# Pacing of the indirect row gathers on the GpSimd queue in the shared edge phase

A Trainium2 kernel in raw Bass, reviewed for correctness before it was run.

## The reference

~~~python
import numpy as np
import jax
import jax.numpy as jnp
def _softmax(x, axis=-1):
    return jax.nn.softmax(x, axis=axis)
def _gelu(x):
    return jax.nn.gelu(x, approximate=True)
def _silu(x):
    return jax.nn.silu(x)
def _sigmoid(x):
    return jax.nn.sigmoid(x)
def _layernorm(x, axis=-1, eps=1e-05):
    m = jnp.mean(x, axis=axis, keepdims=True)
    v = jnp.var(x, axis=axis, keepdims=True)
    return (x - m) / jnp.sqrt(v + eps)
def _scatter_add(tgt, idx, src, axis=0):
    return tgt.at[idx].add(src)
def _segment_sum(src, seg, n):
    return jax.ops.segment_sum(src, seg, n)
kernel_name = 'mk_gnn_ffn_d2_gnn_r16_b53278'
def setup_inputs(seed: int=0):
    np.random.seed(seed)
    _w = jnp.asarray
    def _rec_inputs():
        import jax
        import jax.numpy as jnp
        _gk = jax.random.key(seed)
        x = -0.0003713 + 1 * jax.random.normal(jax.random.fold_in(_gk, 1), (3125, 256), jnp.float32)
        _s = jax.random.randint(jax.random.fold_in(_gk, 2), (25000,), 0, 3125, jnp.int32)
        _d = jax.random.randint(jax.random.fold_in(_gk, 3), (25000,), 0, 3125, jnp.int32)
        _loop = jnp.arange(3125, dtype=jnp.int32)
        src = jnp.concatenate([_s, _d, _loop])
        dst = jnp.concatenate([_d, _s, _loop])
        _o = jnp.argsort(dst, stable=True)
        src = src[_o]
        dst = dst[_o]
        edge_type_200 = jax.random.randint(jax.random.fold_in(_gk, 13), (53125,), 0, 200, jnp.int32)
        edge_weight = jax.random.uniform(jax.random.fold_in(_gk, 14), (53125,), jnp.float32, 0.0, 0.999998)
        return (x, src, dst, edge_type_200, edge_weight)
    x, src, dst, edge_type_200, edge_weight = _rec_inputs()
    def _L0_gnn_setup():
        import jax, jax.numpy as jnp
        import numpy as np
        N_NODES = 3125
        N_EDGES = 50000
        H, D_IN, D_OUT = (4, 256, 64)
        key = jax.random.key(seed)
        ks = jax.random.split(key, 7)
        x = jax.random.normal(ks[0], (N_NODES, D_IN), dtype=jnp.float32)
        idx = jax.random.randint(ks[1], (2, N_EDGES), 0, N_NODES, dtype=jnp.int32)
        elem = jax.random.uniform(ks[2], (N_EDGES,), dtype=jnp.float32)
        Ws = jax.random.normal(ks[3], (H, D_IN, D_OUT), dtype=jnp.float32) * 0.05
        bs = jax.random.normal(ks[4], (H, D_OUT), dtype=jnp.float32) * 0.05
        aw = jax.random.normal(ks[5], (H, 2 * D_OUT + 1), dtype=jnp.float32) * 0.05
        ab = jax.random.normal(ks[6], (H,), dtype=jnp.float32) * 0.05
        return {'x': x, 'idx': idx, 'elem': elem, 'Ws': Ws, 'bs': bs, 'aw': aw, 'ab': ab}
    _L0_gnn_all = _L0_gnn_setup()
    _L0_gnn_in = {k: v for k, v in _L0_gnn_all.items() if k in ('Ws', 'bs', 'aw', 'ab')}
    del _L0_gnn_all
    def _L0_ffn_setup():
        import jax, jax.numpy as jnp
        import numpy as np
        D_MODEL = 256
        N_EXPERTS = 16
        HIDDEN = 512
        SCALE = 0.02
        key = jax.random.key(seed)
        ks = jax.random.split(key, 5)
        x = jax.random.normal(ks[0], (4, 512, D_MODEL), dtype=jnp.float32)
        gate_w = jax.random.normal(ks[1], (D_MODEL, N_EXPERTS), dtype=jnp.float32) * SCALE
        gate_b = jnp.zeros((N_EXPERTS,), dtype=jnp.float32)
        w1 = jax.random.normal(ks[2], (N_EXPERTS, D_MODEL, HIDDEN), dtype=jnp.float32) * SCALE
        w2 = jax.random.normal(ks[3], (N_EXPERTS, D_MODEL, HIDDEN), dtype=jnp.float32) * SCALE
        w3 = jax.random.normal(ks[4], (N_EXPERTS, HIDDEN, D_MODEL), dtype=jnp.float32) * SCALE
        return {'x': x, 'gate_w': gate_w, 'gate_b': gate_b, 'w1': w1, 'w2': w2, 'w3': w3}
    _L0_ffn_all = _L0_ffn_setup()
    _L0_ffn_in = {k: v for k, v in _L0_ffn_all.items() if k in ('gate_w', 'gate_b', 'w1', 'w2', 'w3')}
    del _L0_ffn_all
    def _L1_gnn_setup():
        import jax, jax.numpy as jnp
        import numpy as np
        N, D, E, R = (3125, 256, 40000, 200)
        if __name__ == '__main__':
            out = reference(**setup_inputs())
            print(out.shape, out.dtype)
        key = jax.random.key(seed)
        ks = jax.random.split(key, 12)
        def xavier(k, shape, gain=np.sqrt(2.0)):
            fan_in, fan_out = (shape[0], shape[1])
            bound = gain * np.sqrt(6.0 / (fan_in + fan_out))
            return jax.random.uniform(k, shape, jnp.float32, -bound, bound)
        return {'h': jax.random.normal(ks[0], (N, D), jnp.float32), 'rel_emb': jax.random.normal(ks[1], (R, D), jnp.float32) * 0.1, 'weight_neighbor': xavier(ks[2], (D, D)), 'a': xavier(ks[3], (3 * D, 1)), 'W3': xavier(ks[4], (3 * D, 3 * D)), 'loop_weight': xavier(ks[5], (D, D)), 'evolve_loop_weight': xavier(ks[6], (D, D)), 'src': jax.random.randint(ks[7], (E,), 0, N, jnp.int32), 'dst': jax.random.randint(ks[8], (E,), 0, N, jnp.int32), 'etype': jax.random.randint(ks[9], (E,), 0, R, jnp.int32)}
    _L1_gnn_all = _L1_gnn_setup()
    _L1_gnn_in = {k: v for k, v in _L1_gnn_all.items() if k in ('rel_emb', 'weight_neighbor', 'a', 'W3', 'loop_weight', 'evolve_loop_weight')}
    del _L1_gnn_all
    def _L1_ffn_setup():
        import jax, jax.numpy as jnp
        import numpy as np
        B, S, D = (8, 256, 256)
        H = 4 * D
        CAPACITY = 0.5
        key = jax.random.key(seed)
        ks = jax.random.split(key, 6)
        x = jax.random.normal(ks[0], (B, S, D), dtype=jnp.float32)
        attention_mask = jnp.zeros((B, 1, 1, S), dtype=jnp.float32)
        wr = jax.random.normal(ks[1], (D, 1), dtype=jnp.float32) * 0.02
        br = jnp.zeros((1,), dtype=jnp.float32)
        w1 = jax.random.normal(ks[2], (D, H), dtype=jnp.float32) * 0.02
        b1 = jnp.zeros((H,), dtype=jnp.float32)
        w2 = jax.random.normal(ks[3], (H, D), dtype=jnp.float32) * 0.02
        b2 = jnp.zeros((D,), dtype=jnp.float32)
        return {'x': x, 'attention_mask': attention_mask, 'wr': wr, 'br': br, 'w1': w1, 'b1': b1, 'w2': w2, 'b2': b2}
    _L1_ffn_all = _L1_ffn_setup()
    _L1_ffn_in = {k: v for k, v in _L1_ffn_all.items() if k in ('attention_mask', 'wr', 'br', 'w1', 'b1', 'w2', 'b2')}
    del _L1_ffn_all
    return {'x': x, 'src': src, 'dst': dst, 'edge_type_200': edge_type_200, 'edge_weight': edge_weight, 'L0_gnn_Ws': _L0_gnn_in['Ws'], 'L0_gnn_bs': _L0_gnn_in['bs'], 'L0_gnn_aw': _L0_gnn_in['aw'], 'L0_gnn_ab': _L0_gnn_in['ab'], 'L0_ffn_gate_w': _L0_ffn_in['gate_w'], 'L0_ffn_gate_b': _L0_ffn_in['gate_b'], 'L0_ffn_w1': _L0_ffn_in['w1'], 'L0_ffn_w2': _L0_ffn_in['w2'], 'L0_ffn_w3': _L0_ffn_in['w3'], 'L1_gnn_rel_emb': _L1_gnn_in['rel_emb'], 'L1_gnn_weight_neighbor': _L1_gnn_in['weight_neighbor'], 'L1_gnn_a': _L1_gnn_in['a'], 'L1_gnn_W3': _L1_gnn_in['W3'], 'L1_gnn_loop_weight': _L1_gnn_in['loop_weight'], 'L1_gnn_evolve_loop_weight': _L1_gnn_in['evolve_loop_weight'], 'L1_ffn_attention_mask': _L1_ffn_in['attention_mask'], 'L1_ffn_wr': _L1_ffn_in['wr'], 'L1_ffn_br': _L1_ffn_in['br'], 'L1_ffn_w1': _L1_ffn_in['w1'], 'L1_ffn_b1': _L1_ffn_in['b1'], 'L1_ffn_w2': _L1_ffn_in['w2'], 'L1_ffn_b2': _L1_ffn_in['b2']}
def reference(x, src, dst, edge_type_200, edge_weight, L0_gnn_Ws, L0_gnn_bs, L0_gnn_aw, L0_gnn_ab, L0_ffn_gate_w, L0_ffn_gate_b, L0_ffn_w1, L0_ffn_w2, L0_ffn_w3, L1_gnn_rel_emb, L1_gnn_weight_neighbor, L1_gnn_a, L1_gnn_W3, L1_gnn_loop_weight, L1_gnn_evolve_loop_weight, L1_ffn_attention_mask, L1_ffn_wr, L1_ffn_br, L1_ffn_w1, L1_ffn_b1, L1_ffn_w2, L1_ffn_b2):
    import jax
    import jax.numpy as jnp
    def _L0_gnn_ref(x, idx, elem, Ws, bs, aw, ab):
        import jax, jax.numpy as jnp
        import numpy as np
        N_NODES = 3125
        N_EDGES = 50000
        H, D_IN, D_OUT = (4, 256, 64)
        N = x.shape[0]
        O = Ws.shape[-1]
        feats = jnp.einsum('nd,hdo->hno', x, Ws) + bs[:, None, :]
        aw_src, aw_dst, aw_e = (aw[:, :O], aw[:, O:2 * O], aw[:, 2 * O])
        a_s = jnp.einsum('hno,ho->hn', feats, aw_src)
        a_d = jnp.einsum('hno,ho->hn', feats, aw_dst)
        src, dst = (idx[0], idx[1])
        score = a_s[:, src] + a_d[:, dst] + aw_e[:, None] * elem[None, :] + ab[:, None]
        w = jnp.exp(-jax.nn.relu(score / 20.0))
        dst_f = feats[:, dst]
        seg = lambda vals: jax.ops.segment_sum(vals, src, num_segments=N)
        pooled = jax.vmap(lambda wi, fi: seg(wi[:, None] * fi))(w, dst_f)
        row_sum = jax.vmap(lambda wi: seg(wi))(w)
        out = pooled / row_sum[:, :, None]
        return jnp.transpose(out, (1, 0, 2)).reshape(N, H * O)
    def _L0_ffn_ref(x, gate_w, gate_b, w1, w2, w3):
        import jax, jax.numpy as jnp
        import numpy as np
        D_MODEL = 256
        N_EXPERTS = 16
        HIDDEN = 512
        SCALE = 0.02
        n_experts = w1.shape[0]
        logits = jnp.einsum('bsd,de->bse', x, gate_w) + gate_b
        probs = jax.nn.softmax(logits, axis=-1)
        top_probs, top_idx = jax.lax.top_k(probs, 2)
        top_probs = top_probs / jnp.sum(top_probs, axis=-1, keepdims=True)
        dispatch = jnp.sum(jax.nn.one_hot(top_idx, n_experts, dtype=x.dtype) * top_probs[..., None], axis=-2)
        h1 = jnp.einsum('bsd,edh->bseh', x, w1)
        h2 = jnp.einsum('bsd,edh->bseh', x, w2)
        hidden = jax.nn.silu(h1) * h2
        expert_out = jnp.einsum('bseh,eho->bseo', hidden, w3)
        return jnp.einsum('bseo,bse->bso', expert_out, dispatch)
    def _L1_gnn_ref(h, rel_emb, weight_neighbor, a, W3, loop_weight, evolve_loop_weight, src, dst, etype):
        import jax, jax.numpy as jnp
        import numpy as np
        N, D, E, R = (3125, 256, 40000, 200)
        if __name__ == '__main__':
            out = reference(**setup_inputs())
            print(out.shape, out.dtype)
        n, d = h.shape
        e = src.shape[0]
        in_deg = jax.ops.segment_sum(jnp.ones((e,), h.dtype), dst, num_segments=n)
        loop_message = jnp.where((in_deg > 0)[:, None], h @ loop_weight, h @ evolve_loop_weight)
        W = (W3 @ a)[:, 0]
        w_src, w_dst, w_rel = (W[:d], W[d:2 * d], W[2 * d:])
        rel_e = rel_emb[etype]
        score = h[src] @ w_src + h[dst] @ w_dst + rel_e @ w_rel
        alpha = jnp.exp(jax.nn.leaky_relu(score))[:, None]
        alpha = alpha / jnp.sum(alpha, axis=1, keepdims=True)
        msg = (h[src] + rel_e) @ weight_neighbor * alpha
        agg = jax.ops.segment_sum(msg, dst, num_segments=n)
        node_repr = jax.nn.relu(agg) + loop_message
        return node_repr
    def _L1_ffn_ref(x, attention_mask, wr, br, w1, b1, w2, b2):
        import jax, jax.numpy as jnp
        import numpy as np
        B, S, D = (8, 256, 256)
        H = 4 * D
        CAPACITY = 0.5
        b, s, d = x.shape
        weights = (jnp.einsum('bsd,do->bso', x, wr) + br)[..., 0]
        k = max(1, int(CAPACITY * s))
        kk = k - 1 if k > 1 else 1
        _, idx = jax.lax.top_k(weights, k)
        sel_idx = idx[:, :kk]
        sel = jnp.take_along_axis(x, sel_idx[:, :, None], axis=1)
        h = jax.nn.gelu(jnp.einsum('bkd,dh->bkh', sel, w1) + b1)
        y = jnp.einsum('bkh,hd->bkd', h, w2) + b2
        w_sel = jnp.take_along_axis(weights, sel_idx, axis=1)
        y = y * w_sel[..., None]
        batch_idx = jnp.arange(b)[:, None]
        processed = jnp.zeros_like(x).at[batch_idx, sel_idx].set(y)
        return processed + x
    edge_index = jnp.stack([src, dst])
    x = x + _L0_gnn_ref(_layernorm(x, axis=-1), edge_index, edge_weight, L0_gnn_Ws, L0_gnn_bs, L0_gnn_aw, L0_gnn_ab)
    x = x + _L0_ffn_ref(_layernorm(x, axis=-1)[None], L0_ffn_gate_w, L0_ffn_gate_b, L0_ffn_w1, L0_ffn_w2, L0_ffn_w3)[0]
    x = x + _L1_gnn_ref(_layernorm(x, axis=-1), L1_gnn_rel_emb, L1_gnn_weight_neighbor, L1_gnn_a, L1_gnn_W3, L1_gnn_loop_weight, L1_gnn_evolve_loop_weight, src, dst, edge_type_200)
    x = x + _L1_ffn_ref(_layernorm(x, axis=-1)[None], L1_ffn_attention_mask, L1_ffn_wr, L1_ffn_br, L1_ffn_w1, L1_ffn_b1, L1_ffn_w2, L1_ffn_b2)[0]
    return x
_drawn_inputs = setup_inputs
def setup_inputs(seed=0):
    import zlib
    import numpy as np
    out = dict(_drawn_inputs(seed))
    spreads = {'L0_ffn_gate_b': (0.0, 0.711), 'L1_ffn_b1': (0.0, 0.8), 'L1_ffn_b2': (0.0, 0.8)}
    factors = {'edge_weight': 8.0,
     'L0_gnn_aw': 8.0,
     'L0_gnn_ab': 8.0,
     'L0_ffn_gate_w': 3.64,
     'L0_ffn_w1': 3.353,
     'L0_ffn_w2': 3.306,
     'L0_ffn_w3': 3.303,
     'L1_ffn_wr': 8.0,
     'L1_ffn_w1': 8.0,
     'L1_ffn_w2': 8.0}
    for name, (base, spread) in spreads.items():
        noise = np.random.default_rng([zlib.crc32(name.encode()), seed]).standard_normal(out[name].shape)
        drawn = base * np.exp(spread * noise) if base else spread * noise
        out[name] = jnp.asarray(drawn.astype(out[name].dtype))
    for name, factor in factors.items():
        out[name] = (out[name] * factor).astype(out[name].dtype)
    return out
~~~

## The kernel before

This version passed the check below.

Parts that the change does not touch are left out, as marked.

~~~python
from contextlib import ExitStack
import numpy as np
import concourse.bass as bass
from concourse import mybir
F32 = mybir.dt.float32
I32 = mybir.dt.int32
BF16 = mybir.dt.bfloat16
ALU = mybir.AluOpType
ACT = mybir.ActivationFunctionType
AX = mybir.AxisListType
P = 128
DEPTH = 4
TPG = 4
TPUS = (1, 1)
class Chain:
    def __init__(self, eng, sem):
        self.eng, self.sem, self.n, self.i, self.per = eng, sem, 0, None, 0
    def value(self):
        return self.n if self.i is None else self.i * self.per + (self.n - self.start * self.per)
    def link(self, ins):
        ins.then_inc(self.sem, 1)
        self.n += 1
# ... lines 23 to 28 left out
def build(nc, a, out):
    N, D = a["x"].shape
    E = a["src"].shape[0]
    NT = -(-N // P)
    LAST = N - (NT - 1) * P
    EP = next(p for p in range(P, 0, -1) if E % p == 0)
    EC = E // EP
    H, _, O = a["L0_gnn_Ws"].shape
    R = a["L1_gnn_rel_emb"].shape[0]
    NE, _, FH = a["L0_ffn_w1"].shape
    FF = a["L1_ffn_w1"].shape[1]
    KD = D // P
    MT = (2 * N + NE * (P - 1)) // P
# ... lines 42 to 47 left out
    CH = 5
    NCH = NT // CH
    SELECTED = max(1, N // 2) - 1
    assert NT % CH == 0 and D == 2 * P and H * O == D and R > P
    ctx = ExitStack()
    def dram(name, shape, dt):
        return nc.dram_tensor(name, shape, dt).ap()
# ... lines 55 to 58 left out
    def sb(name, shape, dt=F32, c=ctx):
        return c.enter_context(nc.sbuf_tensor(name, shape, dt))
    def ps(name, shape, c):
        return c.enter_context(nc.psum_tensor(name, shape, F32))
    phase_sems = []
    def sem(name):
        phase_sems.append(nc.alloc_semaphore(name=name))
# ... lines 66 to 70 left out
    X = sb("X", [P, NT, D])
# ... lines 72 to 88 left out
    turn = {e: ctx.enter_context(nc.semaphore(f"turn_{e}")) for e in ("pool", "dve", "act", "sp", "pe")}
    def hold(eng, name):
        eng.sem_inc(turn[name], 1)
    def ring(G, depth):
# ... lines 93 to 108 left out
        def locate(s, dyn, shift):
            if dyn is None:
                g = s + shift
                return None if g < 0 or g >= G else (g, g // depth, g % depth)
            q, r = dyn
            return q * depth + (r + shift), q + (r + shift) // depth, (r + shift) % depth
        def back(eng, s, g, n, per=1, extra=0):
            if not isinstance(g, int) or g - n >= 0:
                eng.wait_ge(s, (g - n + 1) * per + extra)
        return pipeline, locate, back
# ... lines 119 to 137 left out
    class Dense:
# ... lines 139 to 147 left out
        LINKS = 7
# ... lines 149 to 159 left out
        def inverse(self, dve, link, i, t0, n):
            at = bass.ds(t0, n)
            dve.wait_ge(self.std, i + 1)
            hold(dve, "dve")
            link(nc.vector.reciprocal(norm_of[:, 3, at], norm_of[:, 2, at]))
        def moments(self, dve, link, i, t0, n):
# ... lines 166 to 171 left out
        def scalar_std(self, act, i, t0, n):
            act.wait_ge(self.spread, i + 1)
            hold(act, "act")
            var = norm_of[:, 2, bass.ds(t0, n)]
            nc.scalar.activation(var, var, ACT.Sqrt, bias=eps[:, :], scale=1.0 / D).then_inc(self.std, 1)
# ... lines 177 to 180 left out
        def norm(self, dve, at):
            t, q, r = at
            self.back(dve, self.turned, t, CH)
            if self.leaving and (not isinstance(t, int) or t >= CH):
                dve.wait_ge(self.leaving[r], q * 16)
            self.normalised(self.xn[:, r, :], t).then_inc(self.normed, 1)
        def scaled(self, act, at):
            t, q, r = at
            self.back(act, self.turned, t, CH)
            if self.leaving and (not isinstance(t, int) or t >= CH):
                act.wait_ge(self.leaving[r], q * 16)
            nc.scalar.activation(self.xn[:, r, :], X[:, bass.ds(t, 1), :].rearrange("p a d -> p (a d)"), ACT.Identity,
# ... lines 193 to 293 left out
    CB = 25
    NBLK = EC // CB
    NB = NT + 1
    CK = 8
    PIECE = 4096
    COLS = 4 * CK
    ROWS = -(-(EP * CB + NT * 2 * (CK - 1)) // COLS)
    SROWS = ROWS + -ROWS % 16
    KC = COLS // CK
    TILES = 4 * P
    CHUNKS = TILES * P // CK
    assert E == EP * EC and EC % CB == 0 and N < PIECE and ROWS <= P and NBLK * NB <= 512
    UNITS = [(E + NT * (u * P - 1)) // (u * P) for u in TPUS]
    GROUPS = [-(-n * u // TPG) for n, u in zip(UNITS, TPUS)]
    ST = [g * TPG for g in GROUPS]
    UNITS_L = [s // u for s, u in zip(ST, TPUS)]
    FIELDS = (2, 2)
    KINDS = (1, 2)
    assert max(ST) <= TILES
    NUM = 10 * NBLK * NB + NBLK * KC * NB
# ... lines 314 to 318 left out
    COPIES = (2, 1)
# ... lines 320 to 329 left out
    def span(flat, at, n, *shape):
        names = " ".join("abcd"[:len(shape)])
        return flat[0:shape[0] if n is None else n, at:at + int(np.prod(shape))]\
            .rearrange(f"p ({names}) -> p {names}", **dict(zip("abcd", shape)))
    ACT_HOTS = 3 * CB // 5
    FIRST_HOT = 3
# ... lines 336 to 689 left out
    with ExitStack() as c:
# ... lines 691 to 732 left out
        with nc.Block() as block:
# ... lines 734 to 802 left out
            def _(dve):
# ... lines 804 to 816 left out
                es.starts(link, work, psS[:, 0, :], psS[:, 1, :])
                es.select(link, 0, 1, chosen)
                def attention(part, off):
                    aw = awb[:, :, part * O:(part + 1) * O]
                    for j in range(KD):
                        link(v.tensor_tensor(awprod[:, :, :], wcat[:, j, 0:D].rearrange("p (h o) -> p h o", h=H),
                                             aw, ALU.mult))
                        link(v.tensor_reduce(wcat[:, j, D + off:D + off + H], awprod[:, :, :], AX.X, ALU.add))
                    link(v.tensor_tensor(awprod[:, :, :], biasrow[:, 0:D].rearrange("p (h o) -> p h o", h=H),
                                         aw, ALU.mult))
                    return v.tensor_reduce(biasrow[:, D + off:D + off + H], awprod[:, :, :], AX.X, ALU.add)
                for k in range(NBLK):
                    es.mark(dve, link, k, rows, cols, moved)
                    if k == 0:
                        es.select(link, 1, 2, chosen)
                    if k == 1:
                        es.units(link, work)
                        es.chunks(link, work)
                    if k % 2 == 1 and k + 2 < NBLK:
                        es.select(link, k + 2, 2, chosen)
                    if k == 3:
                        es.unit_starts(link, work)
                    if k == 5:
                        es.keep_units(dve, psS[:, 0, :])
                        dve.wait_ge(wloaded, 16 * (KD + 2))
                    if k in (7, 9):
                        attention(*((1, 0) if k == 7 else (0, H))).then_inc(wready, 1)
                    if k == 11:
                        es1.buckets(link, keyi, keyb1, raw[:, 1, :])
                    if k == 13:
                        es1.pack(link, keyi, raw[:, 1, :], raw[:, 0, :])
                        link(v.tensor_copy(es1.field[:, :, 1], raw[:, 2, :]))
                dve.wait_ge(xloaded, 32)
                link(halves(0, NT))
                dn.moments(dve, link, 0, 0, NT)
                def features(at):
                    t, q, r = at
                    if not isinstance(t, int) or t >= CH:
                        dve.wait_ge(fstored[r], q * 16)
                    v.tensor_tensor(frow[:, r, :], dn.psF[:, r % 2, 0:A0], biasrow[:, 0:A0], ALU.add)\
                        .then_inc(fready, 1)
                    v.tensor_tensor(own_f[0][:, 0, bass.ds(t, 1), :].rearrange("p a h -> p (a h)"),
                                    dn.psF[:, r % 2, A0:W0], biasrow[:, A0:W0], ALU.add).then_inc(dn.used, 1)
                    if isinstance(t, int) and t == NT - 4:
                        es.merge(dve, (lines[:, :, :], lines_b))
                    if isinstance(t, int) and t == NT - 2:
                        es.number_rows(dve, link, lines, rowi[:, :, :], rowb)
                dn.run_dve(dve, features)
                dve.wait_ge(dn.used, NT)
                split_own(link, 0)
                es.unpack(dve, link, banks, seg[0][:, :], other[0][:, :], (weight0[:, :],))
            @block.scalar
            def _(act):
                act.wait_ge(consts, 16)
                ready_table(act, ACT.Sqrt)
                act.wait_ge(blank_set, 2)
                for k in range(NBLK):
                    if FIRST_HOT <= k + 1 < NBLK:
                        es.row_hots(act, k + 1, rows)
                    es.take(act, k, psS[:, 2 - k % 2, :], block0)
                    if k >= 1:
                        es.keep_turned(act, k - 1, psS[:, 3, :], ordered)
                es.keep_turned(act, NBLK - 1, psS[:, 3, :], ordered)
                dn.run_act(act)
            @block.tensor
            def _(pe):
                pe.wait_ge(consts, 16)
                pe.wait_ge(es.totals, 1)
                es.count(pe, psS[:, 0, :], psS[:, 1, :])
                for k in range(NBLK):
                    es.place_turned(pe, k, rows, moved, psS[:, 2 - k % 2, :])
                    if k >= 1:
                        es.turn_block(pe, k - 1, psS[:, 3, :], block0)
                    if k == 3:
                        es.turn_units(pe, psS[:, 0, :])
                es.turn_block(pe, NBLK - 1, psS[:, 3, :], block0)
                pe.wait_ge(wready, 2)
                dn.run_pe(pe, wcat)
                es.turn(pe, lines, banks)
    end_phase()
    def edge_phase(l, c, table, width, accw, acc, heads, post):
        tag = f"e{l}_"
        tpu = TPUS[l]
        units = TPG // tpu
        rows = sb(tag + "rows", [P, DEPTH, TPG, width + (R // 2 if l else 0)], c=c)
        gidx = sb(tag + "gidx", [P, DEPTH, TPG], I32, c=c)
        kinds = KINDS[l]
        oh = sb(tag + "oh", [P, DEPTH, TPG, P], BF16 if l else F32, c=c)
        erow = sb(tag + "edge_row", [P, DEPTH, TPG, kinds, P], BF16, c=c)
        ohR = sb(tag + "relation_hot", [P, 2, 2, TPG, P], BF16, c=c) if l else None
        ohT = sb(tag + "ohT", [P, 2, TPG, P], BF16, c=c)
        off_row = sb(tag + "off_row", [P, TPG, P], BF16, c=c) if l else None
        psA = ps(tag + "psA", [P, 2, 512], c)
        sc = sb(tag + "sc", [P, 2, TPG, heads], c=c) if l else \
            psA[:, :, 256:256 + TPG * heads].rearrange("p b (t h) -> p b t h", t=TPG)
        psO = ps(tag + "psO", [P, 4, 512], c)
        names = ("oh_ready", "ohT_ready", "ohR_ready", "off_ready", "own_e", "own_used", "score", "weight", "payload",
                 "summed", "added", "gidx_ready", "counted", "table_done", "acc_zero", "weight_kept")
        S = {n: sem(tag + n) for n in names}
        terms = heads * 3
        seen = sb(tag + "own_of_unit", [P, terms, UNITS_L[l]], BF16, c=c)
        ownT = sb(tag + "own_turned", [NT, terms, P], BF16, c=c)
        at_tile = sb(tag + "at_tile", [NT, UNITS_L[l]], BF16, c=c)
        own_turned, own_placed, own_spread, own_kept, tile_marked = (
            sem(tag + n) for n in ("own_turned", "own_placed", "own_spread", "own_kept", "tile_marked"))
        fetched = [sem(tag + f"rows_landed{r}") for r in range(DEPTH)]
        row_landed = [sem(tag + f"edge_row_landed{r}") for r in range(DEPTH)]
        chain = sem(tag + "chain")
        pipeline, locate, back = ring(GROUPS[l], DEPTH)
        with nc.Block() as block:
            @block.sync
            def _(sp):
                if post.get("sync"):
                    post["sync"](sp, S)
                else:
                    sp.wait_ge(S["acc_zero"], 2)
                def step(s, dyn):
                    at = locate(s, dyn, 0)
                    if at is None:
                        return
                    g, q, r = at
                    back(sp, S["ohT_ready"], g, DEPTH)
                    if l:
                        back(sp, S["ohR_ready"], g, DEPTH)
                    sp.dma_start(erow[:, r, :, :, :].rearrange("p t k e -> p (t k e)"),
                                 seg_d[l][bass.ds(g * TPG, TPG), :].rearrange("t w -> (t w)").partition_broadcast(P))\
                        .then_inc(row_landed[r], 16)
                pipeline(sp, 0, 0, step, post.get("sync_besides", ()))
            @block.gpsimd
            def _(pool):
                nc.gpsimd.memset(acc[:, NT // 2:, :], 0.0).then_inc(S["acc_zero"], 1)
                def step(s, dyn):
                    at = locate(s, dyn, 0)
                    if at is None:
                        return
                    g, q, r = at
                    back(pool, S["summed"], g, DEPTH)
                    pool.wait_ge(S["gidx_ready"], g + 1)
                    hold(pool, "pool")
                    for t in range(TPG):
                        pool.indirect_dma_start(
                            out=rows[:, r, t, 0:width], out_offset=None, in_=table,
                            in_offset=bass.IndirectOffsetOnAxis(ap=gidx[:, r, t:t + 1], axis=0))\
                            .then_inc(fetched[r], 16)
                pipeline(pool, 0, 0, step)
            @block.vector
            def _(dve):
                v = nc.vector
                v.memset(acc[:, 0:NT // 2, :], 0.0).then_inc(S["acc_zero"], 1)
                link = Chain(dve, chain).link
                v.tensor_scalar(at_tile[:, :], unit_tile[l][0:NT, 0:UNITS_L[l]], unumber[0:NT, 0:1], None, ALU.is_equal)\
                    .then_inc(tile_marked, 1)
                per = min(4, terms)
                for k in range(terms // per):
                    dve.wait_ge(own_turned, k + 1)
                    v.tensor_copy(ownT[:, k * per:(k + 1) * per, :],
                                  psO[0:NT, k, 0:per * P].rearrange("p (k n) -> p k n", n=P)).then_inc(own_placed, 1)
                for k in range(terms):
                    dve.wait_ge(own_spread, k + 1)
                    v.tensor_copy(seen[:, k, :], psO[:, 3 if k % 2 else k // 2 % 3, 0:UNITS_L[l]])\
                        .then_inc(own_kept, 1)
                dve.wait_ge(S["acc_zero"], 2)
                if post.get("bulk"):
                    post["bulk"](dve, S, link)
                def onehots(at):
                    g, q, r = at
                    dve.wait_ge(row_landed[r], q * 16 + 16)
                    back(dve, S["own_e"], g, 2)
                    hold(dve, "dve")
                    if l:
                        for k, n in ((0, P), (1, R - P)):
                            ins = v.tensor_scalar(ohR[0:n, r % 2, k, :, :], erow[0:n, r, :, 1, :],
                                                  unumber[0:n, k:k + 1], None, ALU.is_equal)
                        ins.then_inc(S["ohR_ready"], 1)
                    else:
                        v.tensor_scalar(ohT[:, r % 2, :, :], erow[:, r, :, 0, :], unumber[:, 0:1], None, ALU.is_equal)\
                            .then_inc(S["ohT_ready"], 1)
                    if l:
                        back(dve, S["summed"], g, DEPTH)
                        hold(dve, "dve")
                def tiles_of(at):
                    g, q, r = at
                    hold(dve, "dve")
                    return nc.values_load_multi_w_load_instructions(
                        unit_tile[l][0:1, bass.ds(g * units, units)], engines=[mybir.EngineType.DVE], min_val=0,
                        max_val=NT - 1, skip_runtime_bounds_check_because="starts counted up to a unit, less one")[1]
                def add(at, tiles, j):
                    g, q, r = at
                    if j == 0:
                        dve.wait_ge(S["summed"], g + 1)
                    if not (isinstance(g, int) and g == 0 and j == 0):
                        dve.wait_ge(S["added"], g * units + j)
                    d = acc[:, bass.ds(tiles[j], 1), :].rearrange("p a w -> p (a w)")
                    v.tensor_tensor(d, d, psO[:, units * (r % (4 // units)) + j, 0:accw], ALU.add).then_inc(S["added"], 1)
                def step(s, dyn):
                    nxt, now, last = (locate(s, dyn, d) for d in (2, 0, -2))
                    if last is not None:
                        tiles = tiles_of(last)
                    for j, score in enumerate(post["score"]):
                        if now is not None:
                            score(dve, v, now, rows, psA, sc, S, fetched)
                        if last is not None and j < units:
                            add(last, tiles, j)
                    if now is not None:
                        for payload in post["payload"]:
                            payload(dve, v, now, rows, psA, sc, oh, S)
                    if nxt is not None:
                        onehots(nxt)
                    if s == GROUPS[l] and post.get("dve_after"):
                        post["dve_after"](dve)
                pipeline(dve, 2, 2, step, post.get("dve_besides", ()))
            @block.scalar
            def _(act):
                def indices(at):
                    g, q, r = at
                    if not isinstance(g, int) or g >= DEPTH:
                        act.wait_ge(fetched[r], q * (16 * TPG))
                        hold(act, "act")
                    nc.scalar.activation(gidx[:, r, :], other[l][:, bass.ds(g * TPG, TPG)], ACT.Copy)\
                        .then_inc(S["gidx_ready"], 1)
                def turned_hots(at):
                    g, q, r = at
                    act.wait_ge(row_landed[r], q * 16 + 16)
                    act.wait_ge(S["ohT_ready"], g)
                    nc.scalar.activation(off_row[:, :, :], erow[:, r, :, 0, :], ACT.Abs, scale=-1.0, bias=unumber[:, 0:1])\
                        .then_inc(S["off_ready"], 1)
                    back(act, S["own_e"], g, 2)
                    act.wait_ge(S["off_ready"], g + 1)
                    nc.scalar.activation(ohT[:, r % 2, :, :], off_row[:, :, :], ACT.Relu, scale=-1.0, bias=ones[:, 0:1])\
                        .then_inc(S["ohT_ready"], 1)
                def step(s, dyn):
                    soon, nxt, now = (locate(s, dyn, d) for d in (3, 2, 0))
                    if now is not None:
                        post["exp"](act, now, rows, psA, sc, S)
                    if soon is not None:
                        indices(soon)
                    if nxt is not None:
                        if l:
                            turned_hots(nxt)
                        post["counts"](act, nxt, rows, oh, S)
                pipeline(act, 3, 0, step, post.get("act_besides", ()))
            @block.tensor
            def _(pe):
                per = min(4, terms)
                for k in range(terms):
                    ins = pe.matmul(psO[0:NT, k // per, k % per * P:(k % per + 1) * P],
                                    own[l][:, :, :, :].rearrange("p t h j -> p t (h j)")[:, :, k], ident_b[:, :],
                                    start=True, stop=True)
                    if k % per == per - 1:
                        ins.then_inc(own_turned, 1)
                pe.wait_ge(tile_marked, 1)
                pe.wait_ge(own_placed, terms // per)
                for k in range(terms):
                    if k >= 2:
                        pe.wait_ge(own_kept, k - 1)
                    pe.matmul(psO[:, 3 if k % 2 else k // 2 % 3, 0:UNITS_L[l]], ownT[:, k, :], at_tile[:, :],
                              start=True, stop=True).then_inc(own_spread, 1)
                pe.wait_ge(own_kept, terms)
                def step(s, dyn):
                    nxt, last = (locate(s, dyn, d) for d in (1, -1))
                    if nxt is not None:
                        g, q, r = nxt
                        pe.wait_ge(S["ohT_ready"], g + 1)
                        if l:
                            pe.wait_ge(S["ohR_ready"], g + 1)
                        back(pe, S["own_used"], g, 2)
                        if post.get("spread"):
                            back(pe, S["payload"], g, 2)
                        hold(pe, "pe")
                        for t in range(TPG):
                            out = psA[:, r % 2, t * 3 * heads:(t + 1) * 3 * heads]
                            ins = pe.matmul(out, ohT[:, r % 2, t, :], seen[:, :, bass.ds(g * units + t // tpu, 1)]
                                            .rearrange("p k a -> p (k a)"), start=True, stop=(l == 0))
                            if l:
                                pe.matmul(out, ohR[:, r % 2, 0, t, :], relcol[:, 0, :], start=False, stop=False)
                                ins = pe.matmul(out, ohR[0:R - P, r % 2, 1, t, :], relcol[0:R - P, 1, :], start=False,
                                                stop=True)
                        ins.then_inc(S["own_e"], 1)
                    if last is not None:
                        g, q, r = last
                        pe.wait_ge(S["payload"], g + 1)
# ... lines 1098 to 1109 left out
    with ExitStack() as c2:
        acc0 = sb("acc0", [P, NT, A0], c=c2)
        with ExitStack() as c:
# ... lines 1113 to 1120 left out
            def l0_bulk(dve, S, link):
# ... lines 1122 to 1129 left out
                link(v.tensor_tensor(edge_term[:, :, :], edge_term[:, :, :],
                                     abb[:, :].unsqueeze(1).to_broadcast(full), ALU.add))
            def l0_own(dve, v, at, rows, psA, sc, S, fetched):
                g, q, r = at
                dve.wait_ge(S["own_e"], g + 1)
                v.tensor_reduce(sc[:, r % 2, :, :], psA[:, r % 2, 0:TPG * H * 3]
                                .rearrange("p (t h j) -> p t h j", t=TPG, h=H), AX.X, ALU.add).then_inc(S["own_used"], 1)
            def l0_edge(dve, v, at, rows, psA, sc, S, fetched):
                g, q, r = at
                s = sc[:, r % 2, :, :]
                dve.wait_ge(S["own_used"], g + 1)
                v.tensor_tensor(s, s, edge_term[:, bass.ds(g * TPG, TPG), :], ALU.add).then_inc(own_summed, 1)
            def l0_pair(dve, v, at, rows, psA, sc, S, fetched):
                g, q, r = at
                s = sc[:, r % 2, :, :]
                dve.wait_ge(own_summed, g + 1)
                dve.wait_ge(fetched[r], q * (16 * TPG) + 16 * TPG)
                v.tensor_tensor(s, s, rows[:, r, :, D:D + H], ALU.add).then_inc(s_score, 1)
            def l0_clamp(dve, v, at, rows, psA, sc, S, fetched):
                g, q, r = at
                s = sc[:, r % 2, :, :]
# ... lines 1151 to 1162 left out
            def l0_hot(act, at, rows, oh, S):
                g, q, r = at
                act.wait_ge(S["oh_ready"], g)
                hold(act, "act")
                for t in range(TPG):
                    ins = nc.scalar.activation(apart[:, t, :], iota[:, 0:P], ACT.Abs, scale=-1.0,
                                               bias=seg[0][:, bass.ds(g * TPG + t, 1)])
                ins.then_inc(spaced, 1)
                if not isinstance(g, int) or g >= DEPTH:
                    act.wait_ge(S["summed"], g - (DEPTH - 1))
                act.wait_ge(spaced, g + 1)
# ... lines 1174 to 1183 left out
            HOT_TURNS, RUN_TURNS = NB // 2, NBLK // 2 + 1
# ... lines 1185 to 1201 left out
            def l1_w3_sums(q, r):
                if r % 2 == 0:
                    j = (q - (HOT_TURNS + RUN_TURNS)) * 2 + r // 2
                    nc.vector.wait_ge(w3_loaded, 64)
                    hold(nc.vector, "dve")
                    row = w3r[:, bass.ds(j, 1), :].rearrange("p a n -> p (a n)")
                    nc.vector.scalar_tensor_tensor(row, row, 1.0, arow[:, :], ALU.mult, ALU.mult,
                                                   accum_out=wcol[:, bass.ds(j, 1)])
            def l1_hot(q, r):
                if r % 2 == 0:
                    b = (q - 1) * 2 + r // 2
                    hold(nc.vector, "dve")
                    nc.vector.tensor_scalar(es1.hot[:, :, bass.ds(b, 1), :].rearrange("p k a c -> p k (a c)"),
                                            keyb1[:, :].rearrange("p (k c) -> p k c", c=CB),
                                            iota[0:EP, bass.ds(b, 1)], None, ALU.is_equal).then_inc(bucket_marked, 1)
            def l1_runs(q, r):
                n = NB * CB
                if r % 2 == 0:
                    k = (q - (1 + HOT_TURNS)) * 2 + r // 2
                    nc.vector.wait_ge(bucket_marked, NB)
                    hold(nc.vector, "dve")
                    at = bass.ds(k * n, n)
                    nc.vector.tensor_tensor_scan(flat_run[0:EP, at], flat_hot[0:EP, at], nothing,
# ... lines 1225 to 1237 left out
        with ExitStack() as c:
            XN = sb("XN", [P, NT, D], c=c)
# ... lines 1240 to 1274 left out
            LEAD = CH + 3
# ... lines 1276 to 1460 left out
            with ExitStack() as cc:
# ... lines 1462 to 1490 left out
                S = {n: sem("m_" + n) for n in names}
# ... lines 1492 to 1510 left out
                with nc.Block() as block:
                    @block.sync
                    def _(sp):
                        def step(s, dyn):
                            t, q, r = locate(s, dyn, 0)
                            back(sp, S["h2"], t, WD)
                            hold(sp, "sp")
                            e = sp.value_load(texp[0:1, bass.ds(t, 1)], min_val=0, max_val=NE - 1)
                            for w, d in ((w1s, a["L0_ffn_w1"]), (w2s, a["L0_ffn_w2"]), (w3s, a["L0_ffn_w3"])):
# ... lines 1520 to 1652 left out
    with ExitStack() as c4:
# ... lines 1654 to 1656 left out
        with ExitStack() as c:
            wl = sb("wl", [P, KD, 2 * D], c=c)
            with ExitStack() as cc:
# ... lines 1660 to 1675 left out
                LEAD = CH + 3
                with nc.Block() as block:
# ... lines 1678 to 1771 left out
                    def _(act):
                        def step(s, dyn):
# ... lines 1774 to 1780 left out
                            if now is not None:
                                t, q, r = now
                                if not isinstance(t, int) or t >= CH:
                                    act.wait_ge(turned_kept, t - (CH - 1))
                                    hold(act, "act")
                                dn.copy(act, now)
                            if prior is not None:
# ... lines 1788 to 1791 left out
                            if last is not None:
                                t, q, r = last
                                act.wait_ge(dn.product, t + 1)
                                if not isinstance(t, int) or t >= CH:
                                    act.wait_ge(fstored[r], q * 16)
                                hold(act, "act")
                                nc.scalar.activation(frow[:, r, 0:1], dn.psF[:, r % 2, D:D + 1], ACT.Copy)
                                nc.scalar.activation(own_f[1][:, 0, bass.ds(t, 1), :].rearrange("p a h -> p (a h)"),
# ... lines 1800 to 1838 left out
            def l1_counts(act, at, rows, oh, S):
                g, q, r = at
                counts = rows[:, r, :, :].bitcast(BF16)
                act.wait_ge(S["counted"], g)
                hold(act, "act")
                for t in range(TPG):
                    ins = nc.scalar.activation(away[:, t, :], iota_b[:, :], ACT.Abs, scale=-1.0,
# ... lines 1846 to 1849 left out
                nc.scalar.activation(counts[:, :, T1:T1 + R], away[:, :, :], ACT.Relu, scale=-1.0, bias=ones[:, 0:1])\
                    .then_inc(S["counted"], 1)
            def l1_own(dve, v, at, rows, psA, sc, S, fetched):
                g, q, r = at
                dve.wait_ge(S["own_e"], g + 1)
                v.tensor_reduce(mine[:, r % 2, :], psA[:, r % 2, 0:TPG * 3].rearrange("p (t j) -> p t j", t=TPG),
                                AX.X, ALU.add).then_inc(S["own_used"], 1)
            def l1_pair(dve, v, at, rows, psA, sc, S, fetched):
                g, q, r = at
                s = sc[:, r % 2, :, :]
                dve.wait_ge(S["own_used"], g + 1)
                dve.wait_ge(fetched[r], q * (16 * TPG) + 16 * TPG)
                v.tensor_tensor(s, rows[:, r, :, 0:1], mine[:, r % 2, :].unsqueeze(2), ALU.add).then_inc(own_summed, 1)
            def l1_leak(dve, v, at, rows, psA, sc, S, fetched):
                g, q, r = at
                s = sc[:, r % 2, :, :]
                dve.wait_ge(own_summed, g + 1)
                v.scalar_tensor_tensor(s, s, 0.01, s, ALU.mult, ALU.max).then_inc(leaked, 1)
            def l1_shift(dve, v, at, rows, psA, sc, S, fetched):
                g, q, r = at
                s = sc[:, r % 2, :, :]
# ... lines 1871 to 1877 left out
            def l1_inverse(dve, v, at, rows, psA, sc, oh, S):
                g, q, r = at
                dve.wait_ge(S["weight"], g + 1)
                if not isinstance(g, int) or g >= 2:
                    dve.wait_ge(S["payload"], g - 1)
                v.tensor_tensor(inverse[:, r % 2, :], sc[:, r % 2, :, 0], over[:, r % 2, :], ALU.mult).then_inc(tail, 1)
            def l1_share(dve, v, at, rows, psA, sc, oh, S):
                g, q, r = at
                dve.wait_ge(tail, g + 1)
                hold(dve, "dve")
                for t in range(TPG):
                    ins = v.tensor_scalar(oh[:, r, t, :], iota_b[:, 0:P], seg[1][:, bass.ds(g * TPG + t, 1)],
# ... lines 1890 to 1894 left out
            def l1_act_beside(q, r):
                act = nc.scalar
                tile = loops[:, bass.ds(q - 1, 1), :].rearrange("p a n -> p (a n)")
                if r == 0:
                    hold(act, "act")
                    act.activation(staged[:, :, :].rearrange("p j n -> p (j n)"), tile[:, 0:D], ACT.Copy)\
                        .then_inc(staged_ready, 1)
                if r == 2:
                    act.wait_ge(looped, q)
                    hold(act, "act")
                    act.activation(tile, psL[:, :], ACT.Copy).then_inc(loop_kept, 1)
            def l1_pe_beside(q, r):
# ... lines 1907 to 1926 left out
        with ExitStack() as c:
# ... lines 1928 to 1937 left out
            with nc.Block() as block:
                @block.vector
                def _(dve):
                    v = nc.vector
                    link = Chain(dve, chain).link
                    def update(s, dyn):
# ... lines 1944 to 1948 left out
                        dve.wait_ge(received, t + 1)
                        hold(dve, "dve")
                        v.scalar_tensor_tensor(xt, excess, deg[:, 1, at], evolved, ALU.mult, ALU.add).then_inc(looped, 1)
                        dve.wait_ge(gsum, t + 1)
                        v.tensor_tensor(upd[:, r, :], psG[:, b, 0:D], agg, ALU.add).then_inc(added, 1)
                        if not isinstance(t, int) or t >= 1:
                            dve.wait_ge(updated, t)
                            hold(dve, "dve")
                            halves(t - 1, 1)
                        dve.wait_ge(added, t + 1)
# ... lines 1959 to 1964 left out
                def _(act):
                    def step(s, dyn):
                        soon, nxt = (locate(s, dyn, d) for d in (2, 1))
                        if nxt is not None:
# ... lines 1969 to 1974 left out
                            act.wait_ge(cready, t + 1)
                            hold(act, "act")
                            nc.scalar.activation(deg[:, 1, bass.ds(t, 1)], deg[:, 0, bass.ds(t, 1)], ACT.Sign)\
                                .then_inc(received, 1)
                        if soon is not None:
                            t, q, r = soon
                            back(act, cturned, t, CH)
                            hold(act, "act")
                            nc.scalar.activation(cnt[:, r, :],
                                                 acc1[:, bass.ds(t, 1), D:A1].rearrange("p a w -> p (a w)"),
# ... lines 1985 to 2006 left out
    with ExitStack() as c:
        dn = Dense("ln4", c, 1)
        FT = -(-SELECTED // P)
        BITS, DIGITS = 4, 32 // 4
        WAYS = 1 << BITS
        chunks = [range(lo, min(lo + n, FT)) for lo, n in zip(*(lambda s: (np.cumsum([0] + s[:-1]).tolist(), s))(
            [FT % CH] * (FT % CH > 0) + [CH] * (FT // CH)))]
        NH = 2 * FF // P
        HALF = CH * P // 2
        assert FT * P <= N and D + 1 <= 512 and WAYS + 1 <= R and chunks[-1][-1] == FT - 1
        rows_z = dram("normed_rows", (NT * P, D + 1), F32)
        Z = sb("Z", [P, NT, D + 1], c=c)
# ... lines 2019 to 2038 left out
        OWN_Z = 4
# ... lines 2040 to 2046 left out
        G = sb("G", [P, FT, D + 1], c=c)
# ... lines 2048 to 2050 left out
        YF = sb("YF", [P, FT, D], c=c)
# ... lines 2052 to 2303 left out
_INS = ["x", "src", "dst", "edge_type_200", "edge_weight", "L0_gnn_Ws", "L0_gnn_bs", "L0_gnn_aw", "L0_gnn_ab",
# ... lines 2305 to 2307 left out
def kernel(**inputs):
# ... lines 2309 to 2314 left out
    for name in _INS:
        v = _np.ascontiguousarray(inputs[name])
        arrays[f"in_{name}_dram"] = v
        args[name] = nc.dram_tensor(f"in_{name}_dram", v.shape, _mybir.dt.from_np(v.dtype), kind="ExternalInput").ap()
    out = nc.dram_tensor("out_0_dram", (args["x"].shape[0], args["x"].shape[1]), F32, kind="ExternalOutput").ap()
# ... lines 2320 to 2323 left out
~~~

## The change

The edge phase fetches four tiles of table rows per group by indirect DMA into a four-deep ring. The change spreads these gathers out. Gather t of a group is issued only when the landing semaphore of the preceding group has advanced by t + 1 gathers, so about one group of gathers is outstanding at a time instead of several queued groups. The landing counts of each ring slot, and every consumer of the rows, stay as they were.

~~~diff
--- before.py
+++ after.py
@@ -953,8 +953,13 @@
                     back(pool, S["summed"], g, DEPTH)
                     pool.wait_ge(S["gidx_ready"], g + 1)
                     hold(pool, "pool")
                     for t in range(TPG):
+                        if not isinstance(g, int) or g >= 1:
+                            before_r = (r - 1) % DEPTH
+                            pool.wait_ge(fetched[before_r], (q - (r == 0)) * (16 * TPG) + 16 * (t + 1))
+                            if t < TPG - 1:
+                                hold(pool, "pool")
                         pool.indirect_dma_start(
                             out=rows[:, r, t, 0:width], out_offset=None, in_=table,
                             in_offset=bass.IndirectOffsetOnAxis(ap=gidx[:, r, t:t + 1], axis=0))\
                             .then_inc(fetched[r], 16)
~~~

## The check

The check is the build for the chip, then a run in the instruction-level simulator with its race detector on. The run must end, and the outputs must be finite and agree with the reference within bounds. The ways it can end:

A. it passes
B. a data race: two accesses to the same memory (SBUF, PSUM or DRAM) that nothing orders, a PSUM bank conflict among them
C. a semaphore race: a wait that different increments can meet, or an increment or clear that is not ordered with a wait and can change what the wait sees
D. deadlock or hang: instructions wait on each other for ever, whether the build finds the cycle, the simulator stops, or the run times out
E. NaN or inf turns up in an output or on the way
F. wrong values: finite, but they differ from the reference by more than the check allows
G. a read of memory that was never written or still holds another tile's data, or an access out of bounds
H. the build refuses the kernel: no space, an operand or instruction that the hardware rules do not allow, or a check of the builder such as low-precision accumulation
I. the chip stops the program with an error

## The review, before the run

The change touches only the GpSimd step of `edge_phase`, which both layers use. It adds waits and `turn_pool` increments. No address, shape, dtype or arithmetic changes.

**Arithmetic of the new wait.** For group g = 4q + r, the preceding group sits in slot `(r - 1) % DEPTH`. Its round is q for r ≥ 1 and q − 1 for r = 0, which is what `(q - (r == 0))` gives.
- That group raises its semaphore from 64q' to 64q' + 64, and the waits ask for 64q' + 16, 32, 48 and 64.
- g = 1 waits on `fetched[0]` for 16 to 64. g = 4 (q = 1, r = 0) waits on `fetched[3]` for the same values. g = 5 waits on `fetched[0]` for 80 to 128.
- All of these values are reachable. Group 0 is skipped by `g >= 1`.
- In the rolled part of the loop r is a Python integer and only q is symbolic, so the slot choice is static.

**Deadlock.** The waited gathers are issued earlier on the same queue. Nothing they still need comes from the waiting group. `back(pool, S["summed"], g, DEPTH)` and `gidx_ready` are unchanged, so no cycle appears.

**Reuse of `rows` and `gidx`.** A slot is rewritten only after `summed`. ACT rewrites `gidx` only after `fetched[r]` reaches q·64, a full multiple. The readers `l0_pair` and `l1_pair` wait for `q * (16 * TPG) + 16 * TPG`, also the full count. Extra waits can only delay the writer, so data races, stale reads and wrong values are unlikely.

**`turn_pool`.** It is only incremented in the code shown. With 439 units and 110 groups in layer 0, it gains about three extra increments per group, which is harmless.

**Which increments meet the wait.** This is the doubtful place. All four gathers of one group increment the same semaphore: `.then_inc(fetched[r], 16)`. Before the change, every visible wait on `fetched` was for a multiple of 64, so all four gathers had to have finished and their order did not matter. The new wait asks for 16, 32 and 48 on the way.

Take group 0. Its four gathers are issued back to back with no wait between them. Group 1, t = 0 then waits for `fetched[0] >= 16`.
- Up to 64 counts are outstanding from four unordered transfers.
- Gather 0 alone can meet the wait. So can a mix, such as four engine completions from each of the four.
- The waits for 32 and 48 are equally ambiguous. Only t = 3, which asks for 64, has a unique meaning.

Later groups do not repair this. Gather t of group g is released by a count of group g − 1, never by gather t − 1 of its own group, so the four gathers of any group remain unordered with one another.

The Trainium skill's page "DMA: Bandwidth & Descriptors" says that an intermediate semaphore value does not tell which bytes have landed. It also says that two DMAs in flight should not share a semaphore when a wait must tell them apart. Issuing them on one queue does not order their completion.

Nothing reads data on the strength of the partial waits, so the numbers should remain right. A detector that checks whether a wait has one determined set of increments would still object at the first partial wait. `hold(pool, "pool")` does not help, because it increments a different semaphore after the wait has already been met. The visible waits elsewhere ask for whole totals (`xloaded, 32`, `w3_loaded, 64`) or use one semaphore per slot (`row_landed[r]`).

The way to pass is for the detector to treat transfers from one GpSimd queue as completing in order. No line in the code establishes that.

**Least trust:** `pool.wait_ge(fetched[before_r], ... + 16 * (t + 1))` for t = 0, 1, 2.

Chances: A 0.21, B 0.03, C 0.70, D 0.02, E 0.005, F 0.005, G 0.01, H 0.015, I 0.005.

Forecast: C

## The result

The version failed with a semaphore race.

~~~text
SemaphoreRace: Pool (I-2315) waits for semaphore $132 e0_rows_landed0 >= 16, which can be met by Pool (I-2302) (incremented it to 16) and also by Pool (I-2311) (incremented it to 64): on hardware the wait may pass after either.
~~~

## The repair

A later version passed the same check. Against the failing version:

~~~diff
--- before.py
+++ after.py
@@ -948,23 +948,21 @@
                 def step(s, dyn):
                     at = locate(s, dyn, 0)
                     if at is None:
                         return
                     g, q, r = at
                     back(pool, S["summed"], g, DEPTH)
                     pool.wait_ge(S["gidx_ready"], g + 1)
                     hold(pool, "pool")
                     for t in range(TPG):
-                        if not isinstance(g, int) or g >= 1:
-                            before_r = (r - 1) % DEPTH
-                            pool.wait_ge(fetched[before_r], (q - (r == 0)) * (16 * TPG) + 16 * (t + 1))
-                            if t < TPG - 1:
-                                hold(pool, "pool")
+                        if t == TPG // 2 and (not isinstance(g, int) or g >= 1):
+                            pool.wait_ge(fetched[(r - 1) % DEPTH], (q - (r == 0)) * (16 * TPG) + 16 * TPG)
+                            hold(pool, "pool")
                         pool.indirect_dma_start(
                             out=rows[:, r, t, 0:width], out_offset=None, in_=table,
                             in_offset=bass.IndirectOffsetOnAxis(ap=gidx[:, r, t:t + 1], axis=0))\
                             .then_inc(fetched[r], 16)
                 pipeline(pool, 0, 0, step)
             @block.vector
             def _(dve):
                 v = nc.vector
                 v.memset(acc[:, 0:NT // 2, :], 0.0).then_inc(S["acc_zero"], 1)
~~~

## Why

The fault lies in the wait that the change put in front of every gather after group 0. In such a group g, gather t first executes `pool.wait_ge(fetched[before_r], (q - (r == 0)) * (16 * TPG) + 16 * (t + 1))`. With `TPG = 4`, the values within one round are 16, 32, 48 and 64.

The semaphore it waits on counts four separate transfers. Each gather of the preceding group ends with `.then_inc(fetched[r], 16)`, and all four use the same slot `r`. They are issued on the GpSimd queue, and no one of them waits for another. In the failing version a gather waits for counts of the group before it, never for a sibling, so no wait orders the four among themselves.

The message can be placed by counting. A value of 16 on slot 0 needs a waiter whose preceding slot is 0, so r = 1. It also needs q = 0 and t = 0, which is the first gather of group 1. The prefix `e0_` places it in layer 0.

The increments on that slot in that round are the four gathers of group 0, which take it to 16, 32, 48 and 64. I-2302 is reported as the increment to 16 and I-2311 as the increment to 64, so they are the first and the last of the four. In code order all four stand before the wait I-2315.

The wait could pass once the first gather has landed. It could equally pass on engine completions from several of the four while the first is still in flight. The checker reports this as a wait that different increments can meet. The same reasoning covers the waits for 32 and 48. The checker stopped at the first, so those are not run on their own. The wait for 64 needs all four gathers and has one meaning.

Before the change, every printed wait on `fetched` asked for a multiple of 64: `q * (16 * TPG) + 16 * TPG` in the score functions and `q * (16 * TPG)` in `indices`. The order of completion within a group did not matter to them.

The repair removes the three partial values. It keeps one wait per group after group 0, at `t == TPG // 2`, for `(q - (r == 0)) * (16 * TPG) + 16 * TPG`. That total is reached only when all four gathers of the preceding group have landed. No later group can supply the count early. The next gathers into that slot stand later on the same queue, behind `back(pool, S["summed"], g, DEPTH)`.

This removes the ambiguity itself and does not merely hide it from the check. The pacing becomes coarser: two gathers of a group may be issued before the preceding group has fully landed.

The slot choice `(r - 1) % DEPTH`, the round term `(q - (r == 0))` and the guard for group 0 are the same in both versions, so they are not the cause. The place `TPG // 2` is not needed for correctness by anything shown. The full wait at t = 0 should serve as well (not run).

The evidence does not settle whether the moved `hold(pool, "pool")` matters. The failing version had it after the partial waits and still failed. The repaired version keeps it after the full wait, and no run without it is shown.

## On a chip

Probably no wrong data: nothing printed reads `rows` or rewrites `gidx` on the strength of the partial waits, and the readers still ask for the full 64, so only the pacing would be looser than the values suggest. The ambiguity itself is real on the chip, because the skill page "DMA: Bandwidth & Descriptors" states that DMAs in flight that share a semaphore fill its count together and that an intermediate value does not say which bytes landed. That harm stays limited to pacing rests on the code, not on a chip run.

## The review in hindsight

The review chose the right letter and named the line. The deciding step was to ask "Which increments meet the wait" and to compare the step of the waited values, 16, with the number of gathers that share one slot's semaphore, four. It then placed the first failure exactly: "Group 1, t = 0 then waits for `fetched[0] >= 16`", which is the semaphore and value in the tool's message.

It also kept two questions apart. It showed that the full-count readers protect the data, and it still did not conclude a pass, because the detector asks which increments can meet a wait and not whether a reader depends on it. Its remark that the four gathers of a group stay unordered in later groups too closes the idea that the pacing would order them by itself.

## What to carry to other kernels

When a change adds a wait on an existing DMA semaphore, list all transfers that increment it and may be in flight together before the wait passes. If there is more than one, a value short of the total that includes all of them does not say which have landed, even if all were issued on one queue. A wait meant only for pacing is held to the same rule, so check that it asks for that full total, or that each transfer in flight has its own semaphore.
